# A change to a kernel

A Trainium2 kernel in raw Bass. Each change is traced through the code before it is run; then its result is given, and at the end why.

## The inputs

The reference program's inputs, by name, type and shape:

~~~text
x: float32 [64, 32, 256]
ctx_1024: float32 [64, 257, 256]
L0_xattn_Wq: float32 [256, 256]
L0_xattn_bq: float32 [256]
L0_xattn_Wk: float32 [256, 256]
L0_xattn_bk: float32 [256]
L0_xattn_Wv: float32 [256, 256]
L0_xattn_bv: float32 [256]
L0_xattn_Wo: float32 [256, 256]
L0_xattn_bo: float32 [256]
L0_attn_W_attn: float32 [768, 256]
L0_attn_b_attn: float32 [768]
L0_attn_W_proj: float32 [256, 256]
L0_attn_b_proj: float32 [256]
L0_ffn_router_w: float32 [8, 256]
L0_ffn_router_b: float32 [8]
L0_ffn_expert_w: float32 [8, 256, 256]
L0_ffn_expert_b: float32 [8, 256]
~~~

## The kernel

This version passes the check below. Parts that the changes do not touch are left out, as marked.

~~~python
from contextlib import ExitStack
import concourse.bass as bass
from concourse import mybir
F32 = mybir.dt.float32
BF16 = mybir.dt.bfloat16
I32 = mybir.dt.int32
ALU = mybir.AluOpType
ACT = mybir.ActivationFunctionType
AX = mybir.AxisListType
P = 128
B, LQ, D = 64, 32, 256
LK = 257
# ... lines 13 to 16 left out
G = 4
NG = B // G
T = 4
ROWS = G * T
W = LK + 1
SCALE = 0.25
EPS = 1e-5
SHIFT = 8.0
ROUND = 1.5 * 2.0 ** 23
TOL = 2e-5
GUESS = (-0.0292, -0.0017, -0.1859, 0.264)
ACT_ROWS = (range(4), range(4, 7), range(7, 10))
DVE_ROWS = range(10, 16)
JUNK = 4
SLOW_STEPS = 40
class Tile:
# ... lines 33 to 35 left out
    def plus(self, d):
        return Tile(self.i, self.c + d, self.per)
    def from_two(self):
        return not (isinstance(self.n, int) and self.c < 2)
def normalise(nc, block, x_sb, ident, x_nt, sbuf, psum, sem):
    stats = sbuf("ln_stats", [P, NG, 6])
    mv = sbuf("ln_mv", [P, NG, 2])
    var, inv, root = sbuf("ln_var", [P, NG]), sbuf("ln_inv", [P, NG]), sbuf("ln_root", [P, NG])
# ... lines 44 to 48 left out
    def vector(dve):
        v = nc.vector
        for g in range(NG):
            ins = v.bn_stats(stats[:, g, :], x_sb[:, g, :])
# ... lines 53 to 60 left out
        v.reciprocal(inv[:, :], var[:, :]).then_inc(inv_made, 1)
        dve.wait_ge(root_made, 1)
        dve.wait_ge(inv_made, 1)
        v.tensor_tensor(inv[:, :], root[:, :], root[:, :], ALU.mult).then_inc(dve_ln, 1)
        dve.wait_ge(dve_ln, 4)
        v.tensor_tensor(inv[:, :], inv[:, :], var[:, :], ALU.mult).then_inc(dve_ln, 1)
        dve.wait_ge(dve_ln, 5)
        v.tensor_scalar(inv[:, :], inv[:, :], -0.5, 1.5, ALU.mult, ALU.add).then_inc(dve_ln, 1)
        dve.wait_ge(dve_ln, 6)
        v.tensor_tensor(root[:, :], root[:, :], inv[:, :], ALU.mult).then_inc(dve_ln, 1)
        dve.wait_ge(dve_ln, 7)
        for g in range(NG):
            if g >= 2:
                dve.wait_ge(turned, g - 1)
            v.tensor_scalar(x_n[:, g % 2, :], x_sb[:, g, :], mv[:, g, 0:1], root[:, g:g + 1], ALU.subtract, ALU.mult
                            ).then_inc(normed, 1)
    def scalar(act):
        act.wait_ge(inv_made, 1)
        nc.scalar.activation(root[:, :], inv[:, :], ACT.Sqrt).then_inc(root_made, 1)
# ... lines 80 to 83 left out
    def tensor(pe):
        for g in range(NG):
# ... lines 86 to 88 left out
            for c in range(NC):
                mm = nc.tensor.transpose(turned_ps[:, g % 2, c * P:(c + 1) * P], x_n[:, g % 2, c * P:(c + 1) * P], ident[:, :])
            mm.then_inc(turned, 1)
    return vector, scalar, tensor, kept
def queries(nc, a, x_sb, ident, quad_mask, wk, wv, wo, bk, q_t, vl_dram, row):
    with ExitStack() as ctx:
        sb = lambda name, shape, dt=F32: ctx.enter_context(nc.sbuf_tensor(name, shape, dt))
        sem = lambda name: ctx.enter_context(nc.semaphore(name))
# ... lines 97 to 102 left out
        last = sb("last", [P, NC, B])
# ... lines 104 to 112 left out
        with nc.Block() as block:
            ln_vector, ln_scalar, ln_tensor, ln_kept = normalise(nc, block, x_sb, ident, x_nt, sb, ps, sem)
            @block.sync
            def _(sp):
                sp.dma_start(x_sb[:, :, :], a["x"]).then_inc(x_in, 16)
                sp.dma_start(ident[:, :], a["ident"]).then_inc(c_in, 16)
                sp.dma_start(quad_mask[:, :], a["quad_mask"]).then_inc(c_in, 16)
                for t, name in ((wq, "wq"), (wk, "wk"), (wv, "wv"), (wo, "wo"), (bq, "bq"), (bk, "bk"), (bv, "bv"),
                                (bo, "bo"), (last, "ctx_last")):
                    sp.dma_start(t[:], a[name]).then_inc(w_in, 16)
                sp.wait_ge(widened, 1)
                sp.dma_start(vl_dram, vl_wide[:, :, :]).then_inc(vl_out, 16)
# ... lines 125 to 131 left out
            def _(dve):
# ... lines 133 to 136 left out
                for c in range(NC):
                    ins = nc.vector.tensor_copy(bv_b[:, c, :], bv[:, c:c + 1].to_broadcast([P, P]))
# ... lines 139 to 147 left out
                nc.vector.tensor_tensor(x_sb[:, :, :], x_sb[:, :, :], row[:, :].unsqueeze(1).to_broadcast([P, NG, D]),
# ... lines 149 to 151 left out
            def _(act):
                ln_scalar(act)
                act.wait_ge(prepared, 4)
                for k in range(8):
                    act.wait_ge(q_made, k + 1)
                    m, n = k % 2, k // 2
                    nc.scalar.activation(q_t[:, m, n * 512:(n + 1) * 512], q_ps[:, k % 2, :], ACT.Identity,
                                         bias=bq_s[:, m:m + 1], scale=SCALE).then_inc(q_kept, 1)
            @block.tensor
            def _(pe):
# ... lines 162 to 164 left out
                for c in range(NC):
                    mm = nc.tensor.matmul(last_ps[:, 0:D], last[:, c, :], wv[:, c, :], start=(c == 0), stop=(c == NC - 1))
                mm.then_inc(last_made, 1)
                pe.wait_ge(prepared, 4)
                for c in range(NC):
                    nc.tensor.matmul(row_ps[:, 0:D], bv_b[:, c, :], wo[:, c, :], start=(c == 0), stop=False)
# ... lines 171 to 175 left out
                        pe.wait_ge(q_kept, k - 1)
                    for c in range(NC):
                        mm = nc.tensor.matmul(q_ps[:, k % 2, :], wq[:, c, m * P:(m + 1) * P], x_nt[:, c, n * 512:(n + 1) * 512],
                                              start=(c == 0), stop=(c == NC - 1))
                    mm.then_inc(q_made, 1)
def build(nc, a, out):
    with ExitStack() as kernel_ctx:
        keep = lambda name, shape, dt=F32: kernel_ctx.enter_context(nc.sbuf_tensor(name, shape, dt))
# ... lines 184 to 194 stand in the diff
        wk = sb("wk", [P, NC, D])
        wv = sb("wv", [P, NC, D])
        wo = sb("wo", [P, NC, D])
        bk = sb("bk", [P, NC])
        q_t = sb("q_t", [P, NC, B * LQ])
# ... lines 200 to 209 stand in the diff
        ctx_sb = sb("ctx_sb", [P, 2, G, NC, LK])
        k_t = sb("k_t", [P, 2, NC, W])
        q_bd = sb("q_bd", [P, 2, NC, P])
        v_sb = sb("v_sb", [P, 4, G, 2, D])
        s_sb = sb("s_sb", [P, 4, G, T, W])
        sh_sb = sb("sh_sb", [P, 2, G, T, W])
        a_t = sb("a_t", [P, 2, 2, T * P])
        al_t = sb("al_t", [T, 2, P])
        vl = sb("vl", [T, 2, G, D])
        om = sb("om", [P, 2, NC, T, LQ])
        pair_sum = sb("pair_sum", [P, NC, 2, LQ])
        o_sb = sb("o_sb", [P, 2, NC * P])
        y_sb = sb("y_sb", [P, D])
# ... lines 223 to 229 stand in the diff
        top_sum, above, per_mean, lin = small("top_sum"), small("above"), small("per_mean"), small("lin")
        tau = small("tau")
        low = small("low")
        total, ratio, inv = small("total"), small("ratio"), small("inv")
        count = small("count")
        step_ = small("step_")
        neg4, inv4 = small("neg4", 2), small("inv4", 2)
        f4, d4 = small("f4"), small("d4")
        neg5 = small("neg5", 2)
        weight_sum = small("weight_sum", 2)
        off = small("off")
# ... lines 241 to 247 left out
        vl_in = [sem("vl_in0"), sem("vl_in1")]
        k_made, k_kept = sem("k_made"), sem("k_kept")
        v_made, v_kept = sem("v_made"), sem("v_kept")
        s_made, s_kept, sh_kept = sem("s_made"), sem("s_kept"), sem("sh_kept")
        bd_made = sem("bd_made")
        tau4_made, f4_made, tau5_made = sem("tau4_made"), sem("f4_made"), sem("tau5_made")
        weights_made, a_turned, a_kept = sem("weights_made"), sem("a_turned"), sem("a_kept")
        o_made, o_copied, o_masked = sem("o_made"), sem("o_copied"), sem("o_masked")
# ... lines 256 to 263 stand in the diff
                peeled(c)
            with e.Fori(0, (NG - 4) // 4) as i:
                for c in range(3, 7):
                    step(Tile(i, c), True, True, True, True, True)
            for c in range(NG - 1, NG + 3):
                peeled(c)
        with nc.Block() as block:
            @block.sync
            def _(sp):
# ... lines 273 to 275 left out
                def load_vl(g):
                    with nc.allow_non_contiguous_dma(reason="one row of 1 KiB for each quad"):
                        sp.dma_start(vl[:, g.c % 2], vl_dram[bass.ds(g.n * G, G)].rearrange("b t n -> t b n")
# ... lines 279 to 298 left out
            def _(pool):
                def block_diagonal(n, par, first):
                    if not first:
                        pool.wait_ge(s_made, n * 2 - 2)
                    qv = q_t[:, :, bass.ds(n * LQ, LQ)].unsqueeze(2).to_broadcast([P, NC, T, LQ])
                    mv = quad_mask[:, :].unsqueeze(1).unsqueeze(3).to_broadcast([P, NC, T, LQ])
                    nc.gpsimd.tensor_tensor(q_bd[:, par].rearrange("p c (j q) -> p c j q", j=T), qv, mv,
                                            ALU.mult).then_inc(bd_made, 1)
                def gather_output(g, b):
                    n = g.n * G + b
                    pool.wait_ge(o_copied, n + 1)
                    mv = quad_mask[:, :].unsqueeze(1).unsqueeze(3).to_broadcast([P, NC, T, LQ])
# ... lines 311 to 314 left out
                                            ALU.add).then_inc(o_paired, 1)
                    pool.wait_ge(o_paired, n + 1)
                    if b == 0 and not (g.c < 2 and isinstance(g.n, int)):
                        pool.wait_ge(y_made, g.n - 1)
                    nc.gpsimd.tensor_tensor(o_t[:, g.c % 2, :, b * LQ:(b + 1) * LQ], pair_sum[:, :, 0, :], pair_sum[:, :, 1, :],
                                            ALU.add).then_inc(o_kept, 1)
                    pool.wait_ge(o_kept, n + 1)
                def residual(g):
# ... lines 323 to 330 stand in the diff
                        if outputs:
# ... lines 332 to 337 stand in the diff
                def keys(g, b):
                    n = g.n * G + b
                    if b == 0:
                        pe.wait_ge(ctx_in[g.c % 2], (g.half + 1) * 16)
                    for m in range(NC):
                        if not (g.c == 0 and b == 0):
                            pe.wait_ge(k_kept, n * 2 + (m - 1))
                        for c in range(NC):
                            mm = nc.tensor.matmul(k_ps[:, m, 0:LK], wk[:, c, m * P:(m + 1) * P],
                                                  ctx_sb[:, g.c % 2, b, c, :], start=(c == 0), stop=(c == NC - 1))
                        mm.then_inc(k_made, 1)
                def values(g, b):
# ... lines 350 to 352 left out
                    for j in range(2):
                        for c in range(NC):
                            mm = nc.tensor.matmul(v_ps[:, j * D:(j + 1) * D], ctx_sb[:, g.c % 2, b, c, j * P:(j + 1) * P],
                                                  wv[:, c, :], start=(c == 0), stop=(c == NC - 1))
# ... lines 357 to 368 left out
                def turn(g, b):
                    n = g.n * G + b
                    pe.wait_ge(weights_made, n + 1)
# ... lines 372 to 376 left out
                    for t in range(T):
                        for j in range(2):
                            nc.tensor.transpose(t_ps[:, (j * T + t) * P:(j * T + t + 1) * P],
                                                s_sb[:, g.c % 4, b, t, j * P:(j + 1) * P], ident[:, :])
                    nc.tensor.transpose(o_ps[0:T, D:D + P], s_sb[:, g.c % 4, b, :, LM], ident[:, :]
# ... lines 382 to 398 left out
                def project(g, outputs):
                    pe.wait_ge(o_kept, g.n * G + G)
                    pe.wait_ge(o_copied, g.n * G + G)
                    if outputs:
                        pe.wait_ge(a_kept, g.n * G + G + 1)
                    for c in range(NC):
                        mm = nc.tensor.matmul(o_ps[:, D:2 * D], o_t[:, g.c % 2, c, :], wo[:, c, :],
                                              start=(c == 0), stop=(c == NC - 1))
                    mm.then_inc(y_made, 1)
                def step(k, loads, search, refines, outputs, projects):
                    nxt, old = k.plus(1), k.plus(-2)
                    for b in range(G):
                        if loads:
                            keys(nxt, b)
                        if b and loads:
                            scores(nxt, b - 1, 1)
                        if b == 0 and search:
                            scores(k, G - 1, 1)
                        if outputs:
                            turn(old, b)
                        if loads:
                            values(nxt, b)
                        if b == 0 and projects:
                            project(k.plus(-3), outputs)
                        if outputs:
                            output(old, b)
                        if loads:
                            scores(nxt, b, 0)
                steps(pe, step)
            @block.scalar
            def _(act):
                def keep_keys(g, b):
                    n = g.n * G + b
                    for m in range(NC):
# ... lines 433 to 435 left out
                        nc.scalar.activation(k_t[:, b % 2, m, 0:LK], k_ps[:, m, 0:LK], ACT.Identity, bias=bk[:, m:m + 1],
                                             accum_out=k_t[:, b % 2, m, LK:W]).then_inc(k_kept, 1)
# ... lines 438 to 450 left out
                def keep_projected(g, outputs):
                    act.wait_ge(y_made, g.n + 1)
                    if outputs:
# ... lines 454 to 457 left out
                def keep_scores(g, b, pair):
                    n = g.n * G + b
                    act.wait_ge(s_made, n * 2 + (pair + 1))
                    if b == 0 and pair == 0 and g.from_two():
                        act.wait_ge(tau4_made, g.n - 1)
                    nc.scalar.activation(s_sb[:, g.c % 4, b, 2 * pair:2 * pair + 2, :], s_ps[:, :, 0:W], ACT.Copy
                                         ).then_inc(s_kept, 1)
                    nc.scalar.activation(sh_sb[:, g.c % 2, b, 2 * pair:2 * pair + 2, :], s_ps[:, :, 0:W], ACT.Copy,
                                         bias=SHIFT).then_inc(sh_kept, 1)
                len_act = DVE_ROWS[0]
                def exact_excess(g, rows):
                    for r in rows:
                        if r == 0:
                            act.wait_ge(tau4_made, g.n + 1)
                        if r >= JUNK:
                            act.wait_ge(f4_made, g.n * len_act + (r - JUNK + 1))
                        nc.scalar.activation(junk_a[:, r % JUNK, :], s_sb[:, g.c % 4, r // T, r % T, 0:LK], ACT.Relu,
                                             bias=neg4[:, g.c % 2, r:r + 1], accum_out=f4[:, 0, r:r + 1]).then_inc(f4_made, 1)
                def weights(g, b):
                    if b == 0:
                        act.wait_ge(tau5_made, g.n + 1)
                    for t in range(T):
                        row, r = s_sb[:, g.c % 4, b, t, 0:LK], b * T + t
                        ins = nc.scalar.activation(row, row, ACT.Relu, bias=neg5[:, g.c % 2, r:r + 1],
                                                   accum_out=weight_sum[:, g.c % 2, r:r + 1])
                    ins.then_inc(weights_made, 1)
# ... lines 484 to 491 left out
                def step(k, loads, search, refines, outputs, projects):
                    nxt, last, old = k.plus(1), k.plus(-1), k.plus(-2)
                    for b in range(G):
                        if loads:
                            keep_keys(nxt, b)
                        if b and loads:
                            keep_scores(nxt, b - 1, 1)
                        if b == 0 and search:
                            keep_scores(k, G - 1, 1)
                        if outputs:
                            keep_turned(old, b)
                            if b < G - 1:
                                weights(old, b + 1)
                            keep_output(old, b)
                        if b == 0 and projects:
                            keep_projected(k.plus(-3), outputs)
                        if loads:
                            keep_scores(nxt, b, 0)
                            keep_values(nxt, b)
                        if refines and b < 3:
                            exact_excess(last, ACT_ROWS[b])
                        if refines and b == G - 1:
                            weights(last, 0)
                steps(act, step)
            @block.vector
            def _(dve):
                class Chain:
                    def __init__(self, semaphore, per):
                        self.sem, self.per = semaphore, per
                    def start(self, g):
                        self.g, self.n = g, 0
                    def __call__(self, ins, meanwhile=None):
                        self.n += 1
                        ins.then_inc(self.sem, 1)
                        if meanwhile:
                            meanwhile()
                        dve.wait_ge(self.sem, self.g.n * self.per + self.n)
                    def post(self, ins):
                        self.n += 1
                        ins.then_inc(self.sem, 1)
                    def settle(self, open_=0):
# ... lines 533 to 539 stand in the diff
                        if r % T == 0:
                            dve.wait_ge(s_kept, (g.n * G + r // T) * 2 + 2)
                            dve.sem_inc(dve_waited, 1)
                        ins = v.max(top[:, r, :], s_sb[:, g.c % 4, r // T, r % T, 0:LK])
                        if r == ROWS - 1:
                            ins.then_inc(top_made, 1)
# ... lines 546 to 561 stand in the diff
                    for r in range(ROWS):
                        row = sh_sb[:, g.c % 2, r // T, r % T, 0:LK]
                        if r >= JUNK:
                            newton.settle(JUNK - 1)
                        newton.post(v.scalar_tensor_tensor(junk_v[:, r % JUNK, :], row, t[:, 0, r:r + 1], row, ALU.is_gt,
                                                           ALU.mult, accum_out=total[:, 0, r:r + 1]))
                    newton.settle()
                def newton_round(t, fast, inverse, meanwhile):
                    other = lambda j: lambda: meanwhile(j)
                    newton(v.reciprocal(inv[:, 0, :], t[:, 0, :]), other(0))
                    newton(v.tensor_tensor(ratio[:, 0, :], total[:, 0, :], inv[:, 0, :], ALU.mult), other(1))
                    newton(v.tensor_scalar(count[:, 0, :], ratio[:, 0, :], -0.45, ROUND, ALU.add, ALU.add), other(2))
# ... lines 574 to 608 stand in the diff
                        largest(k, range(3 * T, ROWS))
                        dve.wait_ge(top_made, k.n + 1)
                        first_guess(k)
                        newton.start(k)
                        dve.wait_ge(sh_kept, (k.n + 1) * (2 * G))
                        newton(v.tensor_tensor(tau[:, 0, :], tau[:, 0, :], low[:, 0, :], ALU.max))
                        sums_above(k, tau)
                        newton_round(tau, True, inv[:, 0, :], lambda j: exact_excess(last, DVE_ROWS[j:j + 1]) if refines else None)
                        sums_above(k, tau)
                        newton_round(tau, True, inv[:, 0, :], lambda j: largest(nxt, (j,)) if loads and j < T else None)
                        sums_above(k, low)
                    else:
                        if refines:
# ... lines 622 to 653 stand in the diff
                dve.wait_ge(flag_made, 1)
                nc.vector.tensor_copy(flag[:, :], least_all[:, :]).then_inc(flag_made, 1)
                dve.wait_ge(flag_made, 2)
            @block.tensor
            def _(pe):
                pe.wait_ge(least_made, 1)
                nc.tensor.transpose(turned[0:1, 0:P], least[:, :], ident[:, :]).then_inc(flag_turned, 1)
                pe.wait_ge(flag_turned, 1)
def general_cross_attention(nc, a, x_sb, ident, quad_mask, flag, wk, wv, wo, bk, q_t, vl_dram, row):
    with ExitStack() as ctx:
        sb = lambda name, shape, dt=F32: ctx.enter_context(nc.sbuf_tensor(name, shape, dt))
        sem = lambda name: ctx.enter_context(nc.semaphore(name))
        ps = lambda name, shape: ctx.enter_context(nc.psum_tensor(name, shape, F32))
        ctx_sb = sb("g_ctx", [P, G, NC, LK])
        vl = sb("g_vl", [T, G, D])
        k_t = sb("g_k", [P, NC, LK])
        q_bd = sb("g_bd", [P, NC, P])
        v_sb = sb("g_v", [P, 2, D])
        s_sb = sb("g_s", [P, T, LK])
        zeros = sb("g_zeros", [P, LK])
        junk = sb("g_junk", [P, 2, T, LK])
        low, excess, count, inv, neg = (sb(f"g_{n}", [P, T]) for n in ("low", "excess", "count", "inv", "neg"))
# ... lines 676 to 688 left out
        v_made, v_kept, newton, stepped, w_made, turned, a_kept = (sem(f"g_{n}") for n in (
            "v_made", "v_kept", "newton", "stepped", "w_made", "turned", "a_kept"))
        o_made, o_masked, o_kept, y_made, y_kept = (sem(f"g_{n}") for n in ("o_made", "o_masked", "o_kept", "y_made", "y_kept"))
        START, EACH = 3, 4
        with nc.Block() as block:
            def needed(e):
                return e.If(e.value_load(flag[0:1, 0:1], min_val=0, max_val=1) < 1)
            @block.sync
            def _(sp):
                with needed(sp):
                    sp.dma_start(x_sb[:, :, :], a["x"]).then_inc(row_in, 16)
                    with sp.Fori(0, NG) as g:
# ... lines 701 to 704 left out
                        with nc.allow_non_contiguous_dma(reason="one row of 1 KiB for each quad"):
                            sp.dma_start(vl[:, :, :], vl_dram[bass.ds(g * G, G)].rearrange("b t n -> t b n")
# ... lines 707 to 709 left out
            def _(pool):
                with needed(pool):
                    with pool.Fori(0, B) as n:
                        pool.wait_ge(s_made, n)
                        qv = q_t[:, :, bass.ds(n * LQ, LQ)].unsqueeze(2).to_broadcast([P, NC, T, LQ])
                        mv = quad_mask[:, :].unsqueeze(1).unsqueeze(3).to_broadcast([P, NC, T, LQ])
# ... lines 716 to 719 left out
            def _(pe):
                with needed(pe):
                    with pe.Fori(0, NG) as g:
                        pe.wait_ge(loaded, g * 16 + 16)
                        pe.wait_ge(vl_loaded, g * 16 + 16)
                        for b in range(G):
                            n = g * G + b
                            pe.wait_ge(v_kept, n)
                            for m in range(NC):
                                for c in range(NC):
                                    mm = nc.tensor.matmul(kv_ps[:, m, 0:LK], wk[:, c, m * P:(m + 1) * P], ctx_sb[:, b, c, :],
# ... lines 731 to 735 left out
                            for t in range(T):
                                h = slice(64 * (t % 2), 64 * (t % 2) + 64)
                                mm = nc.tensor.matmul(s_ps[:, t, 0:LK], q_bd[h, t // 2, :], k_t[h, t // 2, :],
                                                      start=True, stop=True)
                            mm.then_inc(s_made, 1)
                            for j in range(2):
                                for c in range(NC):
                                    mm = nc.tensor.matmul(kv_ps[:, j, 0:D], ctx_sb[:, b, c, j * P:(j + 1) * P], wv[:, c, :],
# ... lines 744 to 748 left out
                            for t in range(T):
                                for j in range(2):
                                    nc.tensor.transpose(t_ps[:, j, t * P:(t + 1) * P], s_sb[:, t, j * P:(j + 1) * P], ident[:, :])
                            nc.tensor.transpose(o_ps[0:T, D:D + P], s_sb[:, :, LM], ident[:, :]).then_inc(turned, 1)
# ... lines 753 to 766 left out
                        for c in range(NC):
                            mm = nc.tensor.matmul(y_ps[:, 0:D], o_t[:, c, :], wo[:, c, :], start=(c == 0), stop=(c == NC - 1))
# ... lines 769 to 771 left out
            def _(act):
                with needed(act):
                    with act.Fori(0, B) as n:
                        act.wait_ge(k_made, n + 1)
                        for m in range(NC):
                            ins = nc.scalar.activation(k_t[:, m, :], kv_ps[:, m, 0:LK], ACT.Identity, bias=bk[:, m:m + 1])
                        ins.then_inc(k_kept, 1)
                        act.wait_ge(s_made, n + 1)
                        nc.scalar.activation(s_sb[:, :, :], s_ps[:, :, 0:LK], ACT.Copy).then_inc(s_kept, 1)
# ... lines 781 to 787 left out
            def _(dve):
                v = nc.vector
                with needed(dve):
# ... lines 791 to 793 left out
                    v.tensor_tensor(x_sb[:, :, :], x_sb[:, :, :], row[:, :].unsqueeze(1).to_broadcast([P, NG, D]), ALU.add
                                    ).then_inc(row_added, 1)
                    dve.wait_ge(row_added, 1)
                    with dve.Fori(0, NG) as g:
                        for b in range(G):
# ... lines 799 to 801 left out
                            v.tensor_reduce(low[:, :], s_sb[:, :, :], AX.X, ALU.max).then_inc(newton, 1)
                            dve.wait_ge(newton, done + 1)
                            v.tensor_scalar(low[:, :], low[:, :], -1.0, None, ALU.add).then_inc(newton, 1)
                            dve.wait_ge(newton, done + 2)
                            dve.sem_inc(dve_waited, 1)
                            with dve.Fori(0, SLOW_STEPS) as k:
                                at = done + k * EACH + 2
                                for t in range(T):
                                    v.scalar_tensor_tensor(junk[:, 0, t, :], s_sb[:, t, :], low[:, t:t + 1], zeros[:, :],
                                                           ALU.subtract, ALU.max, accum_out=excess[:, t:t + 1])
                                    ins = v.tensor_scalar(junk[:, 1, t, :], s_sb[:, t, :], low[:, t:t + 1], None, ALU.is_gt,
                                                          ALU.add, accum_out=count[:, t:t + 1])
                                ins.then_inc(newton, 1)
                                dve.wait_ge(newton, at + 1)
                                v.tensor_scalar(count[:, :], count[:, :], 1.0, None, ALU.max).then_inc(newton, 1)
                                dve.wait_ge(newton, at + 2)
                                v.reciprocal(inv[:, :], count[:, :]).then_inc(newton, 1)
                                dve.wait_ge(newton, at + 3)
                                v.scalar_tensor_tensor(inv[:, :], excess[:, :], -1.0, inv[:, :], ALU.add, ALU.mult
                                                       ).then_inc(newton, 1)
                                dve.wait_ge(newton, at + 4)
                                v.scalar_tensor_tensor(low[:, :], inv[:, :], 0.0, low[:, :], ALU.max, ALU.add
                                                       ).then_inc(stepped, 1)
                                dve.wait_ge(stepped, n * SLOW_STEPS + k + 1)
                            v.tensor_scalar(neg[:, :], low[:, :], -1.0, None, ALU.mult).then_inc(newton, 1)
                            dve.wait_ge(newton, done + START + EACH * SLOW_STEPS)
                            for t in range(T):
                                ins = v.tensor_scalar(s_sb[:, t, :], s_sb[:, t, :], neg[:, t:t + 1], 0.0, ALU.add, ALU.max)
# ... lines 830 to 832 left out
                            mv = quad_mask[:, :].unsqueeze(1).unsqueeze(3).to_broadcast([P, NC, T, LQ])
                            v.tensor_tensor(om[:, :, :, :], ov, mv, ALU.mult).then_inc(o_masked, 1)
                            dve.wait_ge(o_masked, n + 1)
                            v.tensor_reduce(o_t[:, :, b * LQ:(b + 1) * LQ], om[:, :, :, :].rearrange("p c j q -> p c q j"),
                                            AX.X, ALU.add).then_inc(o_kept, 1)
                            dve.wait_ge(o_kept, n + 1)
                        dve.wait_ge(y_made, g + 1)
                        xt = x_sb[:, bass.ds(g, 1), :].rearrange("p o d -> p (o d)")
# ... lines 841 to 843 left out
def attention_and_experts(nc, a, x_sb, ident, quad_mask, out):
    with ExitStack() as ctx:
        sb = lambda name, shape, dt=F32: ctx.enter_context(nc.sbuf_tensor(name, shape, dt))
        sem = lambda name: ctx.enter_context(nc.semaphore(name))
# ... lines 848 to 864 left out
        q_t, k_t = sb("s_q", [P, 2, NC, P]), sb("s_k", [P, 2, NC, P])
# ... lines 866 to 868 left out
        s_sb = sb("s_s", [P, 2, T * G, LQ])
        top, den, inv = sb("s_top", [P, T * G]), sb("s_den", [P, T * G]), sb("s_inv", [P, T * G])
# ... lines 871 to 912 left out
        def head_mask(n):
            return quad_mask[:, :].unsqueeze(1).unsqueeze(3).to_broadcast([P, n, T, LQ])
        with nc.Block() as block:
# ... lines 916 to 930 left out
            def _(pool):
# ... lines 932 to 939 left out
                def block_diagonal(g):
                    pool.wait_ge(qk_kept, g.n + 1)
                    if g.from_two():
                        pool.wait_ge(s_made, g.n - 1)
                    for c in range(NC):
                        qv = q_t[:, g.c % 2, c, :].rearrange("p (b q) -> p b q", b=G).unsqueeze(2).to_broadcast([P, G, T, LQ])
                        ins = nc.gpsimd.tensor_tensor(q_bd[:, g.c % 2, c].rearrange("p b (j q) -> p b j q", j=T), qv,
                                                      head_mask(G), ALU.mult)
                    ins.then_inc(bd_made, 1)
                def residual_input(g):
                    if g.from_two():
# ... lines 951 to 953 left out
                    xt = x_sb[:, bass.ds(g.n, 1), :].rearrange("p o d -> p (o d)")
                    nc.gpsimd.tensor_tensor(xr[:, g.c % 2, :], xt, row[:, :], ALU.add).then_inc(xr_made, 1)
                def gather_output(g, c):
# ... lines 957 to 965 left out
                    if c == 0 and g.from_two():
# ... lines 967 to 970 left out
                def step(k, prepares, projects, attends, leads, ends):
                    if attends:
                        residual_input(k)
                    if leads:
                        root_of(k.plus(-1))
                    if projects:
                        block_diagonal(k.plus(1))
# ... lines 978 to 982 left out
            def _(pe):
# ... lines 984 to 989 left out
                def turn_first(g):
# ... lines 991 to 993 left out
                    for c in range(NC):
                        mm = nc.tensor.transpose(a_ps[:, c * P:(c + 1) * P], xn1[:, g.c % 2, c * P:(c + 1) * P], ident[:, :])
# ... lines 996 to 1009 left out
                def scores(g):
# ... lines 1011 to 1014 left out
                    for t in range(T):
                        h = slice(64 * (t % 2), 64 * (t % 2) + 64)
                        for b in range(G):
                            at = (t // 2 * G + b) * LQ
                            mm = nc.tensor.matmul(s_ps[:, t % 2, at:at + LQ], q_bd[h, g.c % 2, t // 2, b, :],
                                                  k_t[h, g.c % 2, t // 2, b * LQ:(b + 1) * LQ], start=True, stop=True)
                    mm.then_inc(s_made, 1)
                def turn_probs(g):
                    pe.wait_ge(probs_made, g.n + 1)
                    for t in range(T):
                        mm = nc.tensor.transpose(s_ps[:, t % 2, t // 2 * P:(t // 2 + 1) * P],
                                                 s_sb[:, g.c % 2, t * G:(t + 1) * G, :].rearrange("p b k -> p (b k)"), ident[:, :])
# ... lines 1027 to 1046 left out
                def turn_second(g):
# ... lines 1048 to 1050 left out
                    for c in range(NC):
                        mm = nc.tensor.transpose(c_ps[:, D + c * P:D + (c + 1) * P], xn2[:, g.c % 2, c * P:(c + 1) * P], ident[:, :])
# ... lines 1053 to 1058 left out
                def turn_gates(g, leads):
# ... lines 1060 to 1064 left out
                    nc.tensor.transpose(c_ps[0:E, D:D + P], gate[:, g.c % 2, :], ident[:, :]).then_inc(gate_turned, 1)
# ... lines 1066 to 1077 left out
                def step(k, prepares, projects, attends, leads, ends):
                    nxt, last, done = k.plus(1), k.plus(-1), k.plus(-2)
                    if attends:
                        scores(k)
                    if projects:
                        turn_first(nxt)
# ... lines 1084 to 1110 left out
            def _(act):
# ... lines 1112 to 1136 left out
                def step(k, prepares, projects, attends, leads, ends):
                    nxt, last, done = k.plus(1), k.plus(-1), k.plus(-2)
                    if projects:
                        act.wait_ge(turned1, nxt.n + 1)
                        nc.scalar.activation(xt1[:, nxt.c % 2].rearrange("p c n -> p (c n)"), a_ps[:, 0:D], ACT.Copy).then_inc(kept1, 1)
# ... lines 1142 to 1160 left out
                    if leads:
                        act.wait_ge(turned2, last.n + 1)
# ... lines 1163 to 1166 left out
                    if leads:
                        act.wait_ge(r_top_made, last.n + 1)
# ... lines 1169 to 1172 left out
            def _(dve):
# ... lines 1174 to 1200 left out
                class Chain:
                    def __init__(self, semaphore, per):
                        self.sem, self.per = semaphore, per
                    def start(self, g):
                        self.g, self.n = g, 0
                    def __call__(self, ins):
                        self.n += 1
                        ins.then_inc(self.sem, 1)
                        dve.wait_ge(self.sem, self.g.n * self.per + self.n)
                    def end(self):
                        assert self.n == self.per, self.n
                soft, second, route, total = Chain(softmax, 4), Chain(dve_second, 6), Chain(dve_route, 4), Chain(dve_total, 4)
                def normalise_first(g):
# ... lines 1214 to 1221 left out
                    v.tensor_scalar(xn1[:, g.c % 2, :], xt, mean, root, ALU.subtract, ALU.mult).then_inc(normed1, 1)
# ... lines 1223 to 1245 left out
                def mask_scores(g):
# ... lines 1247 to 1249 left out
                    for u in range(2):
                        for w in range(2):
                            t = 2 * w + u
                            ins = v.tensor_tensor(sv[:, t * G:(t + 1) * G, :],
# ... lines 1254 to 1257 left out
                    v.tensor_tensor(sv, sv, top[:, :].unsqueeze(2).to_broadcast([P, T * G, LQ]), ALU.subtract).then_inc(masked, 1)
                def normalise_probs(g):
# ... lines 1260 to 1263 left out
                    v.tensor_tensor(sv, sv, inv[:, :].unsqueeze(2).to_broadcast([P, T * G, LQ]), ALU.mult).then_inc(probs_made, 1)
                def likeliest(g):
                    dve.wait_ge(l_made, g.n + 1)
                    v.tensor_reduce(r_top[:, :], c_ps[:, D:D + E], AX.X, ALU.max, negate=True).then_inc(r_top_made, 1)
# ... lines 1268 to 1280 left out
                def combine(g, p):
                    at = acc[:, g.c % 2, :]
# ... lines 1283 to 1287 left out
                    for e in (2 * p, 2 * p + 1):
                        ins = v.scalar_tensor_tensor(at, e_ps[:, p % 2, (e % 2) * D:(e % 2 + 1) * D], gate[:, g.c % 2, e:e + 1],
# ... lines 1290 to 1294 left out
                def add_biases(g):
                    dve.wait_ge(eb_made, g.n + 1)
                    at = acc[:, g.c % 2, :]
                    v.tensor_tensor(at, c_ps[:, 0:D], at, ALU.add).then_inc(eb_taken, 1)
                    dve.wait_ge(eb_taken, g.n + 1)
                def step(k, prepares, projects, attends, leads, ends):
                    last, done = k.plus(-1), k.plus(-2)
# ... lines 1302 to 1365 left out
~~~

## The check

Each version is built for the chip and then run in the instruction-level simulator with its race detector on. The run must end, and the outputs must be finite and agree with the reference within bounds. A version can fail by a data race, a semaphore race, a deadlock, NaN or inf, wrong values, a read of memory that it has not written, or a refusal by the build. The simulator fills memory that was never written with NaN and refuses most reads of bytes that still belong to an earlier tile.

## Change 1, to the kernel above

~~~diff
--- before.py
+++ after.py
@@ -184,11 +184,11 @@
         x_sb = keep("x_sb", [P, NG, D])
         ident = keep("ident", [P, P])
         quad_mask = keep("quad_mask", [P, T])
-        ok = keep("ok", [P, ROWS])
+        miss = keep("miss", [P, ROWS])
         flag = keep("flag", [1, 1], I32)
-        cross_attention(nc, a, x_sb, ident, quad_mask, ok, flag)
+        cross_attention(nc, a, x_sb, ident, quad_mask, miss, flag)
         attention_and_experts(nc, a, x_sb, ident, quad_mask, out)
-def cross_attention(nc, a, x_sb, ident, quad_mask, ok, flag):
+def cross_attention(nc, a, x_sb, ident, quad_mask, miss, flag):
     with ExitStack() as ctx:
         sb = lambda name, shape, dt=F32: ctx.enter_context(nc.sbuf_tensor(name, shape, dt))
         sem = lambda name: ctx.enter_context(nc.semaphore(name))
@@ -200,10 +200,10 @@
         vl_dram = nc.dram_tensor("last_values", [B, T, D], F32, kind="Internal").ap()
         row = sb("row", [P, D])
         queries(nc, a, x_sb, ident, quad_mask, wk, wv, wo, bk, q_t, vl_dram, row)
-        fast_cross_attention(nc, a, x_sb, ident, quad_mask, ok, wk, wv, wo, bk, q_t, vl_dram)
-        raise_flag(nc, ident, ok, flag)
+        fast_cross_attention(nc, a, x_sb, ident, quad_mask, miss, wk, wv, wo, bk, q_t, vl_dram)
+        raise_flag(nc, ident, miss, flag)
         general_cross_attention(nc, a, x_sb, ident, quad_mask, flag, wk, wv, wo, bk, q_t, vl_dram, row)
-def fast_cross_attention(nc, a, x_sb, ident, quad_mask, ok, wk, wv, wo, bk, q_t, vl_dram):
+def fast_cross_attention(nc, a, x_sb, ident, quad_mask, miss, wk, wv, wo, bk, q_t, vl_dram):
     with ExitStack() as ctx:
         sb = lambda name, shape, dt=F32: ctx.enter_context(nc.sbuf_tensor(name, shape, dt))
         sem = lambda name: ctx.enter_context(nc.semaphore(name))
@@ -223,7 +223,7 @@
         o_t = sb("o_t", [P, 2, NC, P])
         junk_v = sb("junk_v", [P, JUNK, LK], BF16)
         junk_x = sb("junk_x", [P, 2, LK], BF16)
-        zero = sb("zero", [P, 1])
+        zero, one = sb("zero", [P, 1]), sb("one", [P, 1])
         junk_a = sb("junk_a", [P, JUNK, LK], BF16)
         small = lambda name, n=1, dt=F32: sb(name, [P, n, ROWS], dt)
         top = sb("top", [P, ROWS, 8])
@@ -256,8 +256,9 @@
         o_paired, o_kept = sem("o_paired"), sem("o_kept")
         y_made, y_copied, y_kept = sem("y_made"), sem("y_copied"), sem("y_kept")
         top_made, dve_first, d4_made = sem("top_made"), sem("dve_first"), sem("d4_made")
+        pool_first = sem("pool_first")
         dve_waited = sem("dve_waited")
-        dve_newton, dve_guess, dve_exact, dve_out = (sem(n) for n in ("dve_newton", "dve_guess", "dve_exact", "dve_out"))
+        dve_newton, dve_guess, dve_exact, checked = (sem(n) for n in ("dve_newton", "dve_guess", "dve_exact", "checked"))
         def steps(e, step):
             peeled = lambda c: step(Tile(0, c), *(0 <= c + d < NG for d in (1, 0, -1, -2, -3)))
             for c in range(-1, 3):
@@ -323,8 +324,30 @@
                     pool.wait_ge(y_copied, g.n + 1)
                     xt = x_sb[:, bass.ds(g.n, 1), :].rearrange("p o d -> p (o d)")
                     nc.gpsimd.tensor_tensor(xt, y_sb[:, :], xt, ALU.add).then_inc(y_kept, 1)
+                def refine(g):
+                    pool.wait_ge(f4_made, (g.n + 1) * DVE_ROWS[0])
+                    pool.wait_ge(dve_exact, (g.n + 1) * len(DVE_ROWS))
+                    pool.wait_ge(tau4_made, g.n + 1)
+                    nc.gpsimd.tensor_tensor(d4[:, 0, :], f4[:, 0, :], one[:, 0:1].to_broadcast([P, ROWS]), ALU.subtract
+                                            ).then_inc(d4_made, 1)
+                    pool.wait_ge(d4_made, g.n * 2 + 1)
+                    nc.gpsimd.tensor_tensor(d4[:, 0, :], d4[:, 0, :], inv4[:, g.c % 2, :], ALU.mult).then_inc(d4_made, 1)
+                    pool.wait_ge(d4_made, g.n * 2 + 2)
+                    if g.from_two():
+                        pool.wait_ge(weights_made, (g.n - 1) * G)
+                    nc.gpsimd.tensor_tensor(neg5[:, g.c % 2, :], neg4[:, g.c % 2, :], d4[:, 0, :], ALU.subtract).then_inc(tau5_made, 1)
+                def check_sums(g):
+                    at = g.n * 3
+                    pool.wait_ge(weights_made, g.n * G + G)
+                    nc.gpsimd.tensor_tensor(off[:, 0, :], weight_sum[:, g.c % 2, :], one[:, 0:1].to_broadcast([P, ROWS]), ALU.subtract
+                                            ).then_inc(checked, 1)
+                    pool.wait_ge(checked, at + 1)
+                    nc.gpsimd.tensor_tensor(off[:, 0, :], off[:, 0, :], off[:, 0, :], ALU.mult).then_inc(checked, 1)
+                    pool.wait_ge(checked, at + 2)
+                    nc.gpsimd.tensor_tensor(miss[:, :], off[:, 0, :], miss[:, :], ALU.add).then_inc(checked, 1)
+                    pool.wait_ge(checked, at + 3)
                 def step(k, loads, search, refines, outputs, projects):
-                    nxt, old = k.plus(1), k.plus(-2)
+                    nxt, last, old = k.plus(1), k.plus(-1), k.plus(-2)
                     for b in range(G):
                         if loads:
                             block_diagonal(nxt.n * G + b, b % 2, nxt.c == 0 and b < 2)
@@ -332,6 +355,13 @@
                             gather_output(old, b)
                         if b == 0 and projects:
                             residual(k.plus(-3))
+                        if b == 2 and refines:
+                            refine(last)
+                        if b == 3 and outputs:
+                            check_sums(old)
+                nc.gpsimd.memset(miss[:, :], 0.0)
+                nc.gpsimd.memset(one[:, :], 1.0).then_inc(pool_first, 1)
+                pool.wait_ge(pool_first, 1)
                 steps(pool, step)
             @block.tensor
             def _(pe):
@@ -533,7 +563,7 @@
                         dve.wait_ge(self.sem, self.g.n * self.per + (self.n - open_))
                     def end(self):
                         assert self.n == self.per, self.n
-                newton, guess, exact, result = Chain(dve_newton, 3 * ROWS + 32), Chain(dve_guess, 9), Chain(dve_exact, len(DVE_ROWS)), Chain(dve_out, 3)
+                newton, guess, exact = Chain(dve_newton, 3 * ROWS + 30), Chain(dve_guess, 9), Chain(dve_exact, len(DVE_ROWS))
                 v = nc.vector
                 def largest(g, rows):
                     for r in rows:
@@ -546,16 +576,21 @@
                 def first_guess(g):
                     guess.start(g)
                     eighth, largest_ = top[:, :, 7], top[:, :, 0]
-                    sums = s_sb[:, g.c % 4, :, :, LK].rearrange("p b t -> p (b t)")
-                    guess(v.tensor_reduce(top_sum[:, 0, :], top[:, :, :], AX.X, ALU.add))
-                    guess(v.scalar_tensor_tensor(above[:, 0, :], eighth, -8.0, top_sum[:, 0, :], ALU.mult, ALU.add))
-                    guess(v.tensor_scalar(low[:, 0, :], top_sum[:, 0, :], 8 * SHIFT - 1, 0.125, ALU.add, ALU.mult))
-                    guess(v.scalar_tensor_tensor(low[:, 0, :], largest_, SHIFT - 1, low[:, 0, :], ALU.add, ALU.max))
-                    guess(v.scalar_tensor_tensor(per_mean[:, 0, :].rearrange("p (b t) -> p b t", t=T), s_sb[:, g.c % 4, :, :, LK], -1.0 / LK,
-                                                 eighth.rearrange("p (b t) -> p b t", t=T), ALU.mult, ALU.add))
-                    guess(v.tensor_scalar(lin[:, 0, :], per_mean[:, 0, :], GUESS[3], GUESS[1], ALU.mult, ALU.add))
-                    guess(v.tensor_tensor(lin[:, 0, :], lin[:, 0, :], above[:, 0, :], ALU.mult))
-                    guess(v.scalar_tensor_tensor(lin[:, 0, :], per_mean[:, 0, :], GUESS[2], lin[:, 0, :], ALU.mult, ALU.add))
+                    guess.post(v.tensor_reduce(top_sum[:, 0, :], top[:, :, :], AX.X, ALU.add))
+                    guess.post(v.scalar_tensor_tensor(per_mean[:, 0, :].rearrange("p (b t) -> p b t", t=T), s_sb[:, g.c % 4, :, :, LK], -1.0 / LK,
+                                                      eighth.rearrange("p (b t) -> p b t", t=T), ALU.mult, ALU.add))
+                    guess.settle(1)
+                    guess.post(v.scalar_tensor_tensor(above[:, 0, :], eighth, -8.0, top_sum[:, 0, :], ALU.mult, ALU.add))
+                    guess.settle(1)
+                    guess.post(v.tensor_scalar(lin[:, 0, :], per_mean[:, 0, :], GUESS[3], GUESS[1], ALU.mult, ALU.add))
+                    guess.post(v.tensor_scalar(low[:, 0, :], top_sum[:, 0, :], 8 * SHIFT - 1, 0.125, ALU.add, ALU.mult))
+                    guess.settle(1)
+                    guess.post(v.tensor_tensor(above[:, 0, :], lin[:, 0, :], above[:, 0, :], ALU.mult))
+                    guess.settle(1)
+                    guess.post(v.scalar_tensor_tensor(low[:, 0, :], largest_, SHIFT - 1, low[:, 0, :], ALU.add, ALU.max))
+                    guess.settle(1)
+                    guess.post(v.scalar_tensor_tensor(lin[:, 0, :], per_mean[:, 0, :], GUESS[2], above[:, 0, :], ALU.mult, ALU.add))
+                    guess.settle()
                     guess(v.scalar_tensor_tensor(tau[:, 0, :], lin[:, 0, :], GUESS[0] + SHIFT, eighth, ALU.add, ALU.add))
                     guess.end()
                 def sums_above(g, t):
@@ -574,35 +609,28 @@
                     newton(v.tensor_scalar(count[:, 0, :], count[:, 0, :], -ROUND, 1.0, ALU.add, ALU.max), other(3))
                     newton(v.reciprocal(inverse, count[:, 0, :]), other(4))
                     newton(v.scalar_tensor_tensor(ratio[:, 0, :], total[:, 0, :], -1.0, inverse, ALU.add, ALU.mult), other(5))
-                    newton(v.tensor_tensor(low[:, 0, :], low[:, 0, :], ratio[:, 0, :], ALU.max), other(6))
                     if fast:
-                        newton(v.tensor_tensor(step_[:, 0, :], ratio[:, 0, :], tau[:, 0, :], ALU.subtract), other(7))
-                        newton(v.scalar_tensor_tensor(inv[:, 0, :], step_[:, 0, :], 0.25, count[:, 0, :], ALU.mult, ALU.mult))
-                        newton(v.tensor_tensor(inv[:, 0, :], inv[:, 0, :], step_[:, 0, :], ALU.mult))
-                        newton(v.tensor_tensor(inv[:, 0, :], inv[:, 0, :], ratio[:, 0, :], ALU.add))
-                        newton(v.tensor_tensor(tau[:, 0, :], inv[:, 0, :], low[:, 0, :], ALU.max))
-                def check_sums(g):
-                    dve.wait_ge(weights_made, g.n * G + G)
-                    result.start(g)
-                    result(v.tensor_scalar(off[:, 0, :], weight_sum[:, g.c % 2, :], 1.0, None, ALU.subtract))
-                    result(v.tensor_tensor(off[:, 0, :], off[:, 0, :], off[:, 0, :], ALU.mult))
-                    result(v.scalar_tensor_tensor(ok[:, :], off[:, 0, :], TOL * TOL, ok[:, :], ALU.is_le, ALU.mult))
+                        newton.post(v.tensor_tensor(step_[:, 0, :], ratio[:, 0, :], tau[:, 0, :], ALU.subtract))
+                        newton.post(v.tensor_tensor(low[:, 0, :], low[:, 0, :], ratio[:, 0, :], ALU.max))
+                        meanwhile(6)
+                        newton.settle(1)
+                        newton(v.scalar_tensor_tensor(inv[:, 0, :], step_[:, 0, :], 0.25, count[:, 0, :], ALU.mult, ALU.mult), other(7))
+                        newton(v.tensor_tensor(inv[:, 0, :], inv[:, 0, :], step_[:, 0, :], ALU.mult), other(8))
+                        newton(v.tensor_tensor(tau[:, 0, :], inv[:, 0, :], ratio[:, 0, :], ALU.add), other(9))
+                    else:
+                        newton(v.tensor_tensor(low[:, 0, :], low[:, 0, :], ratio[:, 0, :], ALU.max), other(6))
                 def exact_excess(g, rows):
                     for r in rows:
                         if r == DVE_ROWS[0]:
                             exact.start(g)
+                            dve.wait_ge(tau4_made, g.n + 1)
+                            if not g.c == 0:
+                                dve.wait_ge(tau5_made, g.n)
                         if r >= DVE_ROWS[0] + 2:
                             exact.settle(1)
                         exact.post(v.scalar_tensor_tensor(junk_x[:, r % 2, :], s_sb[:, g.c % 4, r // T, r % T, 0:LK],
                                                           neg4[:, g.c % 2, r:r + 1], zero[:, 0:1].to_broadcast([P, LK]), ALU.add,
                                                           ALU.max, accum_out=f4[:, 0, r:r + 1]))
-                def refine(g):
-                    dve.wait_ge(f4_made, (g.n + 1) * DVE_ROWS[0])
-                    exact.settle()
-                    exact.end()
-                    v.scalar_tensor_tensor(d4[:, 0, :], f4[:, 0, :], -1.0, inv4[:, g.c % 2, :], ALU.add, ALU.mult).then_inc(d4_made, 1)
-                    dve.wait_ge(d4_made, g.n + 1)
-                    v.tensor_tensor(neg5[:, g.c % 2, :], neg4[:, g.c % 2, :], d4[:, 0, :], ALU.subtract).then_inc(tau5_made, 1)
                 def step(k, loads, search, refines, outputs, projects):
                     nxt, last, old = k.plus(1), k.plus(-1), k.plus(-2)
                     if search:
@@ -622,32 +650,30 @@
                             exact_excess(last, DVE_ROWS)
                         if loads:
                             largest(nxt, range(T))
-                    if refines:
-                        refine(last)
                     if search:
                         newton_round(low, False, inv4[:, k.c % 2, :], lambda j: largest(nxt, (T + j,)) if loads and j < T else None)
                         v.tensor_scalar(neg4[:, k.c % 2, :], low[:, 0, :], -1.0, SHIFT, ALU.mult, ALU.add).then_inc(tau4_made, 1)
                         newton.end()
                     elif loads:
                         largest(nxt, range(T, 2 * T))
-                    if outputs:
-                        check_sums(old)
                     if loads:
                         largest(nxt, range(2 * T, 3 * T))
-                v.memset(ok[:, :], 1.0)
                 v.memset(zero[:, :], 0.0).then_inc(dve_first, 1)
                 dve.wait_ge(dve_first, 1)
                 steps(dve, step)
-def raise_flag(nc, ident, ok, flag):
+def raise_flag(nc, ident, miss, flag):
     with ExitStack() as ctx:
         sb = lambda name, shape, dt=F32: ctx.enter_context(nc.sbuf_tensor(name, shape, dt))
         sem = lambda name: ctx.enter_context(nc.semaphore(name))
+        ok, ok_made = sb("ok", [P, ROWS]), sem("ok_made")
         least, least_all = sb("least", [P, 1]), sb("least_all", [1, 1])
         turned = ctx.enter_context(nc.psum_tensor("flag_ps", [P, 512], F32))
         least_made, flag_turned, flag_made = sem("least_made"), sem("flag_turned"), sem("flag_made")
         with nc.Block() as block:
             @block.vector
             def _(dve):
+                nc.vector.tensor_scalar(ok[:, :], miss[:, :], TOL * TOL, None, ALU.is_le).then_inc(ok_made, 1)
+                dve.wait_ge(ok_made, 1)
                 nc.vector.tensor_reduce(least[:, :], ok[:, :], AX.X, ALU.min).then_inc(least_made, 1)
                 dve.wait_ge(flag_turned, 1)
                 nc.vector.tensor_reduce(least_all[:, :], turned[0:1, 0:P], AX.X, ALU.min).then_inc(flag_made, 1)
~~~

### Trace

1. Hunks in order.
   - `ok` becomes `miss` [P,16], passed through three signatures.
   - `one` [P,1] is added.
   - `pool_first` is added and `dve_out` becomes `checked`.
   - Pool gains `refine` and `check_sums` (f4, d4, inv4, neg4, neg5, weight_sum, off, miss), calls at b==2 and b==3, and two memsets.
   - The newton count goes from 3*ROWS+32 to +30; `result` goes.
   - `first_guess` is reordered with `post`/`settle`.
   - `newton_round` loses one clamp and overlaps two instructions.
   - DVE `exact_excess` gains waits on tau4_made and tau5_made.
   - DVE `refine` and `check_sums` go.
   - `raise_flag` builds `ok` from `miss`.

2. Space. Printed tiles of the fast phase: x_sb 16384, ident 512, quad_mask/miss/flag 84, wk/wv/wo 6144, bk 8, q_t 16384, row 1024, ctx_sb 16448, k_t 4128, q_bd 2048, v_sb 32768, s_sb 66048, sh_sb 33024, a_t 8192, al_t 1024, vl 8192, om 2048, pair_sum 512, o_sb 2048, y_sb 1024, o_t 2048, junks 5140, top 512, 22 small slots 1408, zero 4. The sum is 227160 bytes against 229376 for 224 KiB, before the DMA scratch, padding and any tile in left-out lines. The addition is one 4-byte column plus any padding. The exact remainder cannot be formed, but the growth is tiny.

3. Does the newton chain still end at its constant? One clamp of tau, 3×16 posts in `sums_above`, then fast rounds: six calls, two posts, three calls = 11 each. The last round is 6+1 = 7. 1+48+22+7 = 78 = 3*16+30. `newton.end()` holds. The guess has eight posts and one call, 9 as declared.

4. `first_guess` dependences. After posts 1 (top_sum) and 2 (per_mean), `settle(1)` waits 1, and `above` reads top_sum. After 3 it waits 2, and `lin` reads per_mean. Post 5 writes low from top_sum. After 5 it waits 4, so lin and above (3) are done for post 6. After 6 it waits 5, so post 7 may read low. After 7 it waits 6, so post 8 may read `above` and overwrite `lin`. `settle()` waits 8, then tau. Each read has its wait; the arithmetic is the old formula with the partial product held in `above`.

5. Fast round. `step_` and the low clamp are posted; both read ratio, settled by the preceding call. `meanwhile(6)` touches only the exact chain or nothing: `DVE_ROWS[6:7]` is empty and `j < T` is false. `settle(1)` then waits for `step_`. The write to inv follows the settled read of `inverse`. The low clamp is covered by the next call, whose wait counts it, before `sums_above(k, low)`. Indices 7, 8 and 9 also give empty work, so six exact rows are issued as j runs 0..5.

6. Numerics: tau loses its clamp to low. tau = ratio + 0.25·step²·count, with count at least 1, so tau is at least ratio. low still accumulates the maximum and feeds the final inexact sum. Could a row miss the tolerance? Then its squared error makes `miss` exceed TOL*TOL, ok becomes 0 and the general path recomputes. Adding 16 groups' squares can only make the flag stricter. The sign in refine is unchanged: neg4 − (f4−1)·inv4.

7. Pool `refine(g)` inputs. f4 rows 0..9 come from Activation: `f4_made >= (g+1)*10`. Rows 10..15 come from DVE: `dve_exact >= (g+1)*6`. neg4 and inv4 are covered by `tau4_made >= g+1`, the inv4 reciprocal having been awaited before the neg4 instruction issues. For g=0 the values are 10, 6, 1; for g=5, 60, 36, 6; for g=15, 160, 96, 16. d4_made counts two per group, and waits at 2g+1 and 2g+2 match.

8. Overwrites behind refine. neg4 and inv4 slot k%2 are rewritten by DVE in step k while Pool may still read them for group k−2. In step k, `exact_excess(k-1)` first waits `tau5_made >= k-1`, so refine(k−2) is complete. At k=1 the guard `g.c == 0` skips it, rightly, as slot 1 has no earlier reader; at k=2 the wait is 1. In the loop last.c is 2..5, never 0. The same wait guards DVE's f4 rows 10..15 against refine(g−1).

9. Activation's f4 rows 0..9 for group g: is tau4_made enough? No: tau4 of g only implies refine(g−2). But Activation itself, at the end of step g, ran `weights(last, 0)` with `tau5_made >= g`, so refine(g−1) finished before step g+1. neg5 slot reuse is closed by `weights_made >= (g-1)*G`, all weights through g−2.

10. The removed `exact.settle()` and `exact.end()`. junk_x row 10 of the next group follows row 14 of this one; `tau5_made >= g` implies Pool saw dve_exact at 6g. In-place weights over s_sb wait on tau5, hence on DVE's last exact read. These orders survive the removal.

11. `check_sums(g)` runs on Pool in step g+2 at b==3, waiting 4(g+1) weights; Activation finishes `weights(old,3)` in its b==2. Slot reuse: weights(g+2,0) waits `tau5_made >= g+3`, posted by refine(g+2) in Pool step g+3, after check_sums(g) settled with `checked >= 3g+3`. Closed. off and miss are awaited after each write.

12. Cycle search, step k. Pool at b==2 waits on Activation's b==2 rows, which need scores of (nxt,2,0); block_diagonal(nxt,2) is issued before refine on Pool. It waits on DVE's exact rows, issued in the first newton round, needing Activation's b==0 scores of k and refine(k−2) from Pool's earlier step. Activation then waits on tau5 only at b==3, where block_diagonal(nxt,3) follows refine on Pool, and refine needs none of that. No cycle appears among printed lines; some bodies of gather_output, output and keep_values are left out.

13. Operands. All Pool operands are SBUF fp32, as the Trainium skill's GPSIMD page requires by barring PSUM; the broadcast of `one` resembles the passing `quad_mask` form. That page also warns that consecutive Pool instructions do not synchronise cores. Here each core reads its own partitions, and dependent pairs have waits anyway. `pool_first` sits on the memset of `one`; its completion needs every core past the `miss` memset.

14. `raise_flag`: `ok` is written wholly from `miss` and awaited with `ok_made` before the minimum. `miss` is written by Pool's memset and accumulations before that phase. Names match in every printed signature.

15. Weighing: nothing found breaks. The riskiest new access is Activation's rewrite of f4 rows while Pool subtracts from f4; `act.wait_ge(tau5_made, g.n + 1)` in `weights` closes it. For neg4 and inv4 it is `dve.wait_ge(tau5_made, g.n)`. Remaining doubt lies in tight SBUF and left-out bodies. The forecast is that the version passes.

Verdict before the run: it passes the check (chance of passing: 88 in 100).

### Result

The version passed the check.

## Why change 1 passed

A near version failed with a data race:

~~~text
RaceCondition: Single-core race (core 0)
READ(neg4) without proper synchronization with prior op WRITE(neg4) which is DVE instruction #1818, but this READ is only synchronized with DVE instructions through #1817.
Prior Instruction I-6582 : DVE TensorScalarPtr wait:S[dve_newton]>=1248 out=[dt.float32@neg4_set+16:[[32, 128], [1, 16]]] in=[dt.float32@low_set:[[16, 128], [1, 16]], -1, 8] op0=AluOpType.mult reverse0=False op1=AluOpType.add reverse1=False apply_transpose=False is_tensor_scalar_addr=False is_scalar_tensor_tensor=False is_tensor_tensor_scan=False negate_second_output=False  update:S[tau4_made]++1
[cut]
~~~

From that version to this one:

~~~diff
--- before.py
+++ after.py
@@ -624,4 +624,7 @@
                         if r == DVE_ROWS[0]:
                             exact.start(g)
+                            dve.wait_ge(tau4_made, g.n + 1)
+                            if not g.c == 0:
+                                dve.wait_ge(tau5_made, g.n)
                         if r >= DVE_ROWS[0] + 2:
                             exact.settle(1)
~~~

The weakest place is the step after the last search. There `search` is false, so DVE reaches `exact_excess(last, DVE_ROWS)` from the `else` branch, with no guess or Newton round before it. Its rows read `neg4[:, g.c % 2, r:r + 1]`, which DVE wrote at the end of the previous step, marking it only with `tau4_made`.

The near version lacks both waits. Its message names a write of neg4 that waited `S[dve_newton]>=1248`, which is 16 × 78, so group 15, and `neg4_set+16` is slot 1. The read was ordered through #1817; the write is #1818. The new `dve.wait_ge(tau4_made, g.n + 1)` asks for 16 there and closes exactly that pair.

Earlier groups are ordered by the waits of `first_guess` and the Newton chain on later DVE instructions. In the kernel before the change, group 15 was protected by `check_sums(old)`, whose three awaited instructions followed the neg4 write on DVE; the change moves them to Pool.

The rule comes from the message and from the Trainium skill's VectorE page: DVE issue order does not make a per-partition scalar safe to read after its write. The second wait, `dve.wait_ge(tau5_made, g.n)`, guards reuse of neg4, inv4 and f4 against Pool's `refine`; no run shown tests it alone.

On a chip. No chip run of this version is shown, and a pass in the simulator leaves that open.

The trace in hindsight. The forecast was right, but its reasons miss the near version's pair. Steps 8 and 15 close neg4 through `tau5_made`, that is, Pool's reads against DVE's rewrite. DVE's own read after its write is never examined, and `tau4_made` on DVE appears only in step 1. Step 10 follows the removed `exact.settle()`, not the awaited `result` calls that went with `check_sums`.

Step 2 is false in one number: "The sum is 227160". The listed tiles total 227156; `one` brings it to 227160.

The pass settles the space doubt for this build. Step 12's cycle search rested partly on left-out bodies; the run ended, so no deadlock was met.

To carry over. When awaited instructions move off an engine, look for same-engine reads that their waits had been ordering, above all in the peeled last step where other chains are absent.
